# A change to a kernel

A Trainium2 kernel in raw Bass. Each change is traced through the code before it is run; then its result is given, and at the end why.

## The inputs

From the reference program:

~~~python
kernel_name = 'mk_gps_d2_gnn_r16_cf0e25'
~~~

The reference program's inputs, by name, type and shape:

~~~text
x: float32 [3125, 256]
src: int32 [100000]
dst: int32 [100000]
edge_weight: float32 [100000]
L0_gnn_eps: float32 [1]
L0_gnn_W1: float32 [256, 512]
L0_gnn_b1: float32 [512]
L0_gnn_W2: float32 [512, 256]
L0_gnn_b2: float32 [256]
L0_gnn_gamma: float32 [256]
L0_gnn_beta: float32 [256]
L0_mix_t: float32 [4]
L0_mix_w_qkv: float32 [256, 384]
L0_mix_mem_kv: float32 [2, 4, 32, 4]
L0_mix_w_out: float32 [128, 256]
L0_mix_b_out: float32 [256]
L0_mix_g_out: float32 [256]
L0_mix_g_pre: float32 [256]
L0_ffn_Wg: float32 [8, 256]
L0_ffn_bg: float32 [8]
L0_ffn_W1: float32 [8, 1024, 256]
L0_ffn_b1: float32 [8, 1024]
L0_ffn_W2: float32 [8, 256, 1024]
L0_ffn_b2: float32 [8, 256]
L1_gnn_W1: float32 [256, 256]
L1_gnn_b1: float32 [256]
L1_gnn_W2: float32 [256, 256]
L1_gnn_b2: float32 [256]
L1_mix_w_qkv: float32 [1536, 256]
L1_mix_w_out: float32 [256, 512]
L1_mix_b_out: float32 [256]
L1_ffn_Wr: float32 [256, 8]
L1_ffn_W1s: float32 [256, 1024]
L1_ffn_b1s: float32 [1024]
L1_ffn_W2s: float32 [1024, 256]
L1_ffn_b2s: float32 [256]
L1_ffn_W1p: float32 [8, 256, 1024]
L1_ffn_b1p: float32 [8, 1024]
L1_ffn_W2p: float32 [8, 1024, 256]
L1_ffn_b2p: float32 [8, 256]
~~~

## The kernel

This version passes the check below. Parts that the changes do not touch are left out, as marked.

~~~python
from contextlib import ExitStack
import concourse.bass as bass
from concourse import mybir
F32 = mybir.dt.float32
I32 = mybir.dt.int32
BF16 = mybir.dt.bfloat16
F32R = mybir.dt.float32r
ALU = mybir.AluOpType
ACT = mybir.ActivationFunctionType
AX = mybir.AxisListType.X
AXY = mybir.AxisListType.XY
N = 3125
D = 256
T = 25
G = 7
NP = T * 128
# ... lines 17 to 54 left out
def program(nc, ctx, a, out):
    at, sems = {}, {}
    def S(name):
        if name not in sems:
            sems[name] = ctx.enter_context(nc.semaphore(name))
        return sems[name]
# ... lines 61 to 75 left out
    XT = sb("XT", [128, 2, NP])
# ... lines 77 to 123 left out
    B = [b[:, :] for b in bankt]
# ... lines 125 to 147 left out
    def keys(t, o):
        return t[:, o:o + WINDOWS].bitcast(BF16).rearrange("p (w two) -> p w two", two=2)
    lo2, key2 = keys(DR, 1600), keys(DR, 0)
# ... lines 151 to 315 left out
    def keys_act(e):
        for f in range(FILLS):
            e.wait_ge(S("keyT"), f + 1)
            e.copy(lo2[:, windows_of(f), :], twice(fill_of(f))).then_inc(S("lo16"), 1)
# ... lines 320 to 332 left out
    def highs_act(e, f):
        e.wait_ge(S("keyT"), 2 * FILLS + f + 1)
        e.copy(parts2[f][:, :, 0, :], twice(part_of(f))).then_inc(S("lo16"), 1)
    def dve_step(f, k):
        return FILLS + 4 * (f // 2) + 2 * k + f % 2 + 1
    def act_step(f, k):
        return FILLS + 6 * (f // 2) + 2 * k + f % 2 + 1
    def rest_of(f):
        o = windows_of(f)
        return left[f][:, 0:o.stop - o.start]
    def first_rest_dve(e, f):
        e.wait_ge(S("lo16"), act_step(f, 0))
        e.tensor_tensor(rest_of(f), part_of(f), parts2[f][:, :, 0, 0], ALU.subtract).then_inc(S("key16"), 1)
    def mids_act(e, f):
        e.wait_ge(S("key16"), dve_step(f, 0))
        e.copy(parts2[f][:, :, 1, :], twice(rest_of(f))).then_inc(S("lo16"), 1)
    def second_rest_dve(e, f):
        e.wait_ge(S("lo16"), act_step(f, 1))
        e.tensor_tensor(rest_of(f), rest_of(f), parts2[f][:, :, 1, 0], ALU.subtract).then_inc(S("key16"), 1)
    def lows_act(e, f):
        e.wait_ge(S("key16"), dve_step(f, 1))
        e.copy(parts2[f][:, :, 2, :], twice(rest_of(f))).then_inc(S("lo16"), 1)
    st6 = small[:, 100:250].rearrange("p (t k) -> p t k", k=6)
    mv = small[:, 250:300].rearrange("p (t k) -> p t k", k=2)
    rstd = small[:, 300:325]
    nbias = small[:, 350:375]
    PAIRS = (T + 1) // 2
    def pair(p):
        return 2 * p, min(2, T - 2 * p)
    def add_pe(e, k, p, ready):
        t0, n = pair(p)
        ready(t0, n)
        if p >= 2:
            e.wait_ge(S("xadd"), PAIRS * (k // 2) + p - 1)
        for j in range(n):
            for c in range(2):
                t = e.transpose(B[4 + p % 2][:, j * D + c * 128:j * D + (c + 1) * 128],
                                (XT, H)[k // 2][:, c, (t0 + j) * 128:(t0 + j + 1) * 128], ident)
        t.then_inc(S("addT"), 1)
    def add_dve(e, k, p):
        t0, n = pair(p)
        e.wait_ge(S("addT"), PAIRS * (k // 2) + p + 1)
        e.tensor_tensor(X[:, t0:t0 + n, :], X[:, t0:t0 + n, :],
                        B[4 + p % 2][:, 0:n * D].rearrange("p (t d) -> p t d", d=D), ALU.add).then_inc(S("xadd"), 1)
        e.wait_ge(S("xadd"), PAIRS * (k // 2) + p + 1)
    def normed(k, g):
        return (2 * T + G) * k + 2 * (tiles_of(g)[-1] + 1) + g + 1
    def statistics_dve(e, k, g, ready):
        ts = tiles_of(g)
        n = normed(k, g) - 1 - 2 * len(ts)
        for t in ts:
            ready(t)
            e.bn_stats(st6[:, t, :], X[:, t, :]).then_inc(S("norm"), 1)
        for j, t in enumerate(ts):
            e.wait_ge(S("norm"), n + j + 1)
            e.bn_aggr(mv[:, t, :], st6[:, t, :]).then_inc(S("norm"), 1)
        e.wait_ge(S("norm"), n + 2 * len(ts))
    def norm_dve(e, k, ready, spare=None):
        for g in range(G):
            ts, i = tiles_of(g), G * k + g + 1
            o = slice(ts[0], ts[-1] + 1)
            statistics_dve(e, k, g, ready)
            e.tensor_scalar(rstd[:, o], mv[:, o, 1], 1.0, 1e-5, ALU.mult, ALU.add).then_inc(S("var"), 1)
            e.wait_ge(S("std"), i)
            e.reciprocal(rstd[:, o], rstd[:, o]).then_inc(S("norm"), 1)
            e.wait_ge(S("norm"), normed(k, g))
            e.scalar_tensor_tensor(nbias[:, o], mv[:, o, 0], -1.0, rstd[:, o], ALU.mult, ALU.mult).then_inc(S("nb"), 1)
            if g:
                turn_dve(e, k, g - 1)
            if spare is not None:
                spare(g)
        turn_dve(e, k, G - 1)
    def norm_act(e, k, spare=None):
        for g in range(G):
            ts, i = tiles_of(g), G * k + g + 1
            o = slice(ts[0], ts[-1] + 1)
            e.wait_ge(S("var"), i)
            e.sqrt(rstd[:, o], rstd[:, o]).then_inc(S("std"), 1)
            e.wait_ge(S("nb"), i)
            for t in ts:
                e.activation(XN[:, t, :], X[:, t, :], ACT.Identity, scale=rstd[:, t:t + 1],
                             bias=nbias[:, t:t + 1]).then_inc(S("xn"), 1)
            if g:
                turn_act(e, k, g - 1)
# ... lines 417 to 428 stand in the diff
                m = e.transpose(bk[:, j * 128:(j + 1) * 128], XN[:, t, c * 128:(c + 1) * 128], ident)
            m.then_inc(S("xT"), 1)
    BOTH = {1: (3, 4, 5, 6), 3: ()}
# ... lines 432 to 447 stand in the diff
        for t in tiles_of(g):
            for c in range(2):
                m = e.matmul(B[7][:, t * 8:t * 8 + 128].rearrange("p (r k) -> p r k", k=8), XT[:, c, t * 128:(t + 1) * 128],
                             wg[k // 2][:, c, :].unsqueeze(1).to_broadcast([128, 16, 8]),
                             start=(c == 0), stop=(c == 1), skip_group_check=True)
        if g == G - 1:
            m.then_inc(S("score"), 1)
    def warm_pe(e, bank, n):
        for _ in range(n):
            e.matmul(B[bank][:, 0:128], ident, tri, start=True, stop=True)
    def norm_pe(e, k, ready=None):
        for g in range(G):
            if ready is not None:
                for p in range(2 * g, min(2 * g + 2, PAIRS)):
                    add_pe(e, k, p, ready)
# ... lines 463 to 469 stand in the diff
        if ready is not None:
            scores_pe(e, k, G - 2)
            scores_pe(e, k, G - 1)
    def x_added(e, k):
        def ready(t):
            if t == 0 and k == 1:
                e.wait_ge(S("x_re"), 80)
            if t % 2 == 0:
                add_dve(e, k, t // 2)
        return ready
    def x_back(e):
        def ready(t):
            if t in BACK:
                e.wait_ge(S(f"sp{BACK.index(t)}"), 16)
        return ready
    class Group:
        def __init__(self, wide, base, space, n):
            self.wide, self.base, self.space, self.n = wide, base, space, n
        def rows_of_blocks(self, k):
            o = self.base + k * self.space
            return self.wide[:, o:o + (128 + k) * self.n].rearrange("p (t c) -> p t c", c=128 + k)
        def q(self):
            return self.rows_of_blocks(0)
        def k(self, n):
            return self.rows_of_blocks(1)[:, 0:n, 0:128]
        def one(self):
            return self.rows_of_blocks(2)[:, :, 128:129]
        def tile(self, i, k):
            o = self.base + k * self.space + (128 + k) * i
            return self.wide[:, o:o + 128 + (k == 2)]
        def qkv(self, i):
            o, s = self.base + 128 * i, self.space + i
            return self.wide[:, o:o + 3 * s].rearrange("p (k c) -> p k c", c=s)[:, :, 0:128]
    wide_r1 = nc.alloc_sbuf_tensor_at("wide_r1", [128, 4096], F32, offset=at["R1"])
    sections = [Group(wide_wb, 0, 2838, 22), Group(wide_r1, 2048, 388, 3)]
    QT = [sections[t // 22].tile(t % 22, 0) for t in range(T)]
    KT = [sections[t // 22].tile(t % 22, 1) for t in range(T)]
    VT = [sections[t // 22].tile(t % 22, 2) for t in range(T)]
    groups = [(sections[0].q()[:, 0:11, :], sections[0].k(22)[:, 0:11, :], 0, 11),
              (sections[0].q()[:, 11:22, :], sections[0].k(22)[:, 11:22, :], 11, 11),
              (sections[1].q(), sections[1].k(3), 22, 3)]
    sd = small[:, 300:350].rearrange("p (k t) -> p k t", k=2)
    rs = small[:, 832:857]
    grow = small[:, 325:350]
    qm, qd = small[:, 375:475], small[:, 475:575]
    km, kb, kmore = small[:, 575:703], small[:, 704:832], small[:, 100:228]
    k2 = small[:, 904:906]
    s2, r2 = small[:, 906:931], small[:, 931:956]
    cwo = yob[1][:, 0, :]
    qt = [SC[:, i, :] for i in range(2)]
    junk = [yob[0][:, 0, :], yob[0][:, 1, :], yob[1][:, 1, :], SC[:, 2, 0:D]]
    LENGTHS = {2: slice(0, 12), 4: slice(12, 20), 6: slice(20, T)}
    M0P_KMAX, M0P_KALL, M0P_CTX, M0P_MASKED, M0P_CWO = range(5)
    M0A_PLACES, M0A_KEXP, M0A_MEM = WG - COUNTED, WG - COUNTED + 1, WG - COUNTED + 5
    M0V_W, M0V_RS, M0V_GROW, M0V_REL, M0V_KMAX, M0V_DIAG, M0V_KSUB, M0V_MEM, M0V_MASKED, M0V_CTX, M0V_CWO = (
        0, 2, 5, 6, 7, 8, 9, 13, 14, 15, 16)
    HEAD_SCALE = 32 ** -0.5
    def rows_of(t):
        return 128 if t < T - 1 else LAST
    def full_of(t0, n):
        return n if t0 + n < T else n - 1
    def qk_bank(t):
        return B[4 + t % 4]
    def out_bank(t):
        return B[2 + 2 * (t // 4 % 2) + t % 4 // 2]
    def out_of(t):
        return out_bank(t)[:, t % 2 * D:(t % 2 + 1) * D]
    def tiles_evacuated(g):
        return range(4 * (g - 2), T if g == G - 1 else 4 * (g - 1)) if g >= 2 else range(0)
    def first_norm_dve(e, c):
        for g in range(G):
            ts, i = tiles_of(g), g + 1
            o = slice(ts[0], ts[-1] + 1)
            if g == 0:
                e.wait_ge(S("x_in0"), 16)
                e.wait_ge(S("set"), 4)
            if g == 3:
                e.wait_ge(S("x_in1"), 32)
            statistics_dve(e, 0, g, lambda t: None)
            c.add(e.tensor_scalar(sd[:, 1, o], mv[:, o, 1], 1.0, None, ALU.mult))
# ... lines 550 to 567 left out
        turn_dve(e, 0, G - 1)
# ... lines 569 to 585 left out
    def first_norm_act(e):
        for g in range(G):
            ts, i = tiles_of(g), g + 1
            o = slice(ts[0], ts[-1] + 1)
# ... lines 590 to 592 left out
            for t in ts:
# ... lines 594 to 597 left out
            for t in tiles_evacuated(g):
                if t == 4 * (G - 2):
                    turn_act(e, 0, G - 1)
# ... lines 601 to 606 left out
    def first_norm_pe(e):
        for g in range(G):
# ... lines 609 to 611 left out
        first_products_pe(e, G - 1)
    def first_products_pe(e, g):
        if g == 0:
            e.wait_ge(S("mix0_dve"), M0V_W + 2)
        e.wait_ge(S("xt0"), g + 1)
        e.wait_ge(S("xt1"), g + 1)
        for t in tiles_of(g):
            if t >= 4:
                e.wait_ge(S("qkv"), t - 3)
            e.matmul(qk_bank(t)[:, 0:384], XT[:, 0, t * 128:(t + 1) * 128], gw[:, 0, :], start=True, stop=False)
            e.matmul(qk_bank(t)[:, 0:384], XT[:, 1, t * 128:(t + 1) * 128], gw[:, 1, :], start=False, stop=True).then_inc(S("qk"), 1)
    def mix0_pe(e):
# ... lines 624 to 627 left out
        warm_pe(e, 2, 24)
# ... lines 629 to 641 left out
        for j in range(G + 1):
            if j < G:
# ... lines 644 to 648 left out
                for k, t in enumerate(tiles_of(j)):
# ... lines 650 to 658 left out
    def outs_pe(e, j):
# ... lines 660 to 662 left out
        for k, t in enumerate(tiles_of(j)):
# ... lines 664 to 674 left out
    def mix0_act(e):
# ... lines 676 to 681 left out
        for i, (_, k, t0, n) in enumerate(groups):
# ... lines 683 to 691 left out
        for j in range(G + 1):
            if j < G:
# ... lines 694 to 697 left out
                e.copy(qt[j % 2][:, 0:n], B[j % 2][:, 0:n]).then_inc(S("qt"), 1)
            if j == 0:
                continue
            ts = tiles_of(j - 1)
            for t in ts:
# ... lines 703 to 706 left out
            e.wait_ge(S("sq"), ts[-1] + 1)
            o = slice(ts[0], ts[-1] + 1)
# ... lines 709 to 744 left out
    def mix0_dve(e, c):
# ... lines 746 to 785 left out
        for j in range(G):
            ts = tiles_of(j)
            o = slice(ts[0], ts[-1] + 1)
# ... lines 789 to 792 left out
            for t0 in ts[::2]:
# ... lines 794 to 849 left out
    def hots_pe(e, n):
# ... lines 851 to 853 left out
        for w in octets(n):
            bk = B[w % 4]
            if w >= 4:
                e.wait_ge(S("wev"), w - 3)
            elif w < 2:
                e.wait_ge(S("qt"), G)
            else:
                e.wait_ge(S("xmix"), PAIRS)
            for q in range(4):
# ... lines 863 to 865 left out
                e.matmul(bk[:, o:o + 2 * KEYS], lo, key[:, 0:2 * KEYS], start=(q == 0), stop=False, skip_group_check=True)
                for p in (2, 3):
                    m = e.matmul(bk[:, o + KEYS:o + 2 * KEYS], lo, key[:, p * KEYS:(p + 1) * KEYS],
                                 start=False, stop=(q == 3 and p == 3), skip_group_check=True)
            m.then_inc(S("win"), 1)
    def hots_act(e, n):
        for w in octets(n):
# ... lines 873 to 882 left out
            for i, (to, name) in enumerate(((CNT, "cev"), (AWB, "wev"))):
                e.copy(to[b % 2][:, :, 8 * j:8 * j + 8].rearrange("p h (q r) -> p q h r", r=2), bank[:, :, i]).then_inc(S(name), 1)
# ... lines 885 to 903 left out
    def sums_pe(e, b, i):
        bk = B[4 + b % 2]
# ... lines 906 to 912 left out
        for h in range(T * i // 8, T * (i + 1) // 8):
            for x in (xnh, xnl):
                m = e.matmul(bk[:, 0:D], CNT[b % 2][:, h, :], x[:, h * D:(h + 1) * D],
# ... lines 916 to 918 left out
    def sums_act(e, b):
# ... lines 920 to 922 left out
        e.copy(sums[b % 2], B[4 + b % 2][:, 0:D]).then_inc(S("sev"), 1)
# ... lines 924 to 928 left out
    def sums_dve(e, b):
        n = columns_of(b)
        to = XT[:, :, 128 * b:128 * b + n]
# ... lines 932 to 940 left out
    def layer1_pe(e, q, hc):
# ... lines 942 to 950 left out
        for c in range(2):
            m = e.matmul(B[6 + hc // 2][:, hc % 2 * 256:hc % 2 * 256 + w], w1[:, c, hc * 128:(hc + 1) * 128], XT[:, c, o],
# ... lines 953 to 970 left out
    def layer2_act(e, q):
# ... lines 972 to 974 left out
        for c in range(2):
            e.activation(XT[:, c, o], B[6][:, c * 256:c * 256 + w], ACT.Identity, bias=b2c[:, c:c + 1]).then_inc(S("lay"), 1)
    def stats_dve(e, q):
        o = pair_cols(q)
        e.wait_ge(S("lay"), 6 * q + 6)
        for c in range(2):
            e.bn_stats(bst[:, c, q, :], XT[:, c, o.start:min(N, o.stop)]).then_inc(S("bst"), 1)
# ... lines 982 to 986 left out
    def layers_pe(e, b, i):
        for part, (later, at) in enumerate(PARTS_AT):
# ... lines 989 to 1001 left out
    def count_act(e):
        highs_act(e, 2)
        for b in range(T + 6):
            for i in range(8):
                if has_batch(b, i):
                    hots_act(e, 8 * b + i)
                if b == 0 and 1 <= i < 6:
                    if i == 1:
                        e.wait_ge(S("fold"), 2 * WG)
                    e.copy(xnh[:, fifth(i - 1)], xn_all[:, fifth(i - 1)]).then_inc(S("xnh"), 1)
# ... lines 1012 to 1025 left out
    def count_dve(e, d):
# ... lines 1027 to 1058 left out
        for j in range(SHARED_BANDS):
            h = XT[:, 1, fives(j)]
# ... lines 1061 to 1064 left out
    def count_pool(e):
# ... lines 1066 to 1070 left out
        with e.Else():
# ... lines 1072 to 1076 left out
            e.tensor_scalar(XT[:, :, :], XT[:, :, :], epsc, None, ALU.mult).then_inc(S("xts"), 1)
            e.wait_ge(S("xts"), 3)
            with e.Fori(0, EDGES) as i:
                s, d = ends(e, i)
                for c in range(2):
                    e.dma_start(XT[:, c, bass.ds(d, 1)], XD[bass.ds(s, 1), c * 128:(c + 1) * 128].rearrange("o p -> p o"),
# ... lines 1083 to 1125 left out
    def band_act(e, j):
        for c in range(1 if j < SHARED_BANDS else 2):
            h = XT[:, c, fives(j)]
# ... lines 1129 to 1194 left out
    def route_act(e, L):
# ... lines 1196 to 1213 left out
        e.copy(r.probT, B[7][0:2 * T + 1, 384:512]).then_inc(S("probs"), 1)
# ... lines 1215 to 1422 left out
    wbr2, xtr, drr = rounded("WB", 2 * PC, P1 + P2), rounded("XT", 2 * PC), rounded("DR", PC)
    r1r, war, scr = rounded("R1", 2 * PC), rounded("wa", PC), rounded("SC", 4 * TS)
    xt_all = XT[:, :, :].rearrange("p c n -> p (c n)")
# ... lines 1426 to 1466 left out
    def load_sp(e, L, half, u, i):
# ... lines 1468 to 1471 left out
        for k, (f, t) in enumerate(span[half]):
# ... lines 1473 to 1508 left out
    def parts_act(e, L, half, u, pieces=(0, 1)):
# ... lines 1510 to 1512 left out
        for k in pieces:
# ... lines 1514 to 1520 left out
            e.copy(h[:, k * HID:(k + 1) * HID], wraw[half][k][:, 0:HID]).then_inc(name, 1)
        if 1 not in pieces:
            return
        e.copy(b, wraw[half][1][:, HID:]).then_inc(name, 1)
# ... lines 1525 to 1580 left out
    def turned_act(e, L, i):
# ... lines 1582 to 1585 left out
        e.copy(xh_, B[4]).then_inc(S("xs"), 1)
# ... lines 1587 to 1637 left out
        if_used(e, L, i, lambda: second_dve(e, L, i), lambda: owed(e, "yd", tile_of(L, i), 1))
    def first_pe(e, L, f, u, w):
# ... lines 1640 to 1642 left out
        for hp in range(4):
            if f:
                e.wait_ge(S("act1"), 4 * (f - 1) + hp + 1)
            for q in range(2):
                hc = 2 * hp + q
                for c in range(2):
                    for n, (p, x) in enumerate(((wh, xh_), (wh, xl_), (wl, xh_))):
# ... lines 1650 to 1652 left out
    def second_pe(e, L, f, u, w):
# ... lines 1654 to 1659 left out
        bk = B[5 + f % 2]
        for s in range(w // 128):
            for hc in range(8):
                for n, (x, p) in enumerate(((hh, wh), (hh, wl), (hl, wh))):
                    m = e.matmul(bk[:, s * D:(s + 1) * D], x[:, hc * w + s * 128:hc * w + (s + 1) * 128],
# ... lines 1665 to 1677 left out
    def slots_pe(e, L):
        turned_pe(e, L, 0)
        for i in range(NSLOT):
# ... lines 1681 to 1692 left out
            if i == 0 and L == 0:
                warm_pe(e, 5, 10)
# ... lines 1695 to 1763 left out
    def shared_x(i):
        return XT[:, :, i * TS:i * TS + shared_w(i)]
# ... lines 1766 to 1775 left out
        e.tensor_tensor(xv, xv, b2.unsqueeze(1).to_broadcast([128, n, D]), ALU.add).then_inc(S("yd"), 1)
# ... lines 1777 to 1808 left out
    xth, xtl = (v.rearrange("p (c n) -> p c n", c=2) for v in (hr_[:, :], XNr[:, :]))
    kvh, kvl = (piece(wbr2, i).rearrange("p (c n) -> p c n", c=2) for i in range(2))
# ... lines 1811 to 1823 left out
    def key_bank(t):
        return B[t % 4]
    def value_bank(t):
        return B[4 + t % 3]
    def cols_of(g):
        return slice(g * 512, min((g + 1) * 512, NP))
    def key_weights_act(e):
        e.wait_ge(S("centred"), 2)
        for c in range(2):
            e.copy(kvh[:, c], wkv[:, c]).then_inc(S("high1"), 1)
    def key_weights_dve(e):
        for i in range(2):
            e.wait_ge(S("high1"), 0 + i + 1)
            e.tensor_tensor(kvl[:, i], wkv[:, i], kvh[:, i].bitcast(F32), ALU.subtract).then_inc(S("low1"), 1)
    def split_act(e, g):
        e.wait_ge(S("xt0"), 2 * G + g + 1)
        e.wait_ge(S("xt1"), 2 * G + g + 1)
        for c in range(2):
            e.copy(xth[:, c, cols_of(g)], XT[:, c, cols_of(g)]).then_inc(S("high1"), 1)
    def split_dve(e, g):
        for k in range(2):
            e.wait_ge(S("high1"), 2 + 2 * g + k + 1)
            e.tensor_tensor(xtl[:, k, cols_of(g)], XT[:, k, cols_of(g)], xth[:, k, cols_of(g)].bitcast(F32),
                            ALU.subtract).then_inc(S("low1"), 1)
    def mix1_act(e):
        for t in range(T + 2):
            if t >= 2:
                _, g8 = norms_of(t - 2)
                e.wait_ge(S("kvnorm"), t - 1)
                e.sqrt(g8, g8).then_inc(S("kvroot"), 1)
            if t >= T:
                continue
            sq = sqbuf[t % 2]
            if t >= 2:
                e.wait_ge(S("kvsum"), t - 1)
            for c2, bk in enumerate((key_bank(t), value_bank(t))):
                e.wait_ge(S("kvm"), 2 * t + c2 + 1)
                e.activation(sq[:, c2 * 512:(c2 + 1) * 512], bk, ACT.Square).then_inc(S("kvsq"), 1)
            if t >= 4:
                e.wait_ge(S("dots"), t - 3)
            e.copy(kvbuf[t % 4][:, 512:1024], value_bank(t)).then_inc(S("vals"), 1)
            if t % 4 == 0 and t + 4 < T:
                split_act(e, t // 4 + 1)
    def mix1_dve(e, c):
        for t in range(T + 2):
            if t >= 2:
                _, g8 = norms_of(t - 2)
                e.wait_ge(S("kvroot"), t - 1)
                c.add(e.reciprocal(g8, g8))
                if t >= 6:
                    e.wait_ge(S("dots"), t - 5)
                c.wait()
                e.tensor_tensor(kvbuf[(t - 2) % 4][:, 0:512].rearrange("p (g d) -> p g d", d=64),
                                key_bank(t - 2).rearrange("p (g d) -> p g d", d=64),
                                g8.unsqueeze(2).to_broadcast([128, 8, 64]), ALU.mult).then_inc(S("keys"), 1)
            if t >= T:
                continue
            v16, g8 = norms_of(t)
            if t >= 4:
                e.wait_ge(S("keys"), t - 3)
            e.wait_ge(S("kvsq"), 2 * t + 2)
            e.tensor_reduce(v16, sqbuf[t % 2].rearrange("p (g d) -> p g d", d=64), AX, ALU.add).then_inc(S("kvsum"), 1)
            e.wait_ge(S("kvsum"), t + 1)
            c.add(e.tensor_scalar(v16, v16, 1.0 / 64, 1e-5, ALU.mult, ALU.add))
            c.wait()
            e.tensor_tensor(g8, v16[:, 0:8], v16[:, 8:16], ALU.mult).then_inc(S("kvnorm"), 1)
            if t % 4 == 0 and t + 4 < T:
                split_dve(e, t // 4 + 1)
        for t in range(3):
            project_low(e, 0, t)
        e.wait_ge(S("dots"), T)
        e.scalar_tensor_tensor(bd, dt4, 1.0 / N, mask64.unsqueeze(1).to_broadcast([128, 4, 128]),
                               ALU.mult, ALU.mult).then_inc(S("mixed_dve"), 1)
        for t in range(3, 5):
            project_low(e, 0, t)
        for i in range(2):
            e.wait_ge(S("mixed_pe"), MIXP_RJ + i + 1)
            e.tensor_copy(rj[:, 2 * i:2 * i + 2, :], B[RJ_BANKS[i]].rearrange("p (j n) -> p j n", j=2)).then_inc(S("mixed_dve"), 1)
        for t in range(5, 8):
            project_low(e, 0, t)
        e.wait_ge(S("mixed_pe"), MIXP_MW + 1)
        e.tensor_copy(mw, B[MW_BANK].rearrange("p (c n) -> p c n", c=2)).then_inc(S("mixed_dve"), 1)
        biases_dve(e, c)
        for t in range(8, T):
            project_low(e, 0, t)
        for t in range(T):
            e.wait_ge(S("mixed_pe"), MIXP_OUT + t + 1)
            e.tensor_tensor(X[:, t, :], X[:, t, :], out_bank1(t)[:, 0:D], ALU.add).then_inc(S("mixed_dve"), 1)
            e.wait_ge(S("mixed_dve"), MIXV_OUT + 2 * (t + 1) - 1)
# ... lines 1913 to 1923 stand in the diff
                for j in range(4):
                    m = e.matmul(dt4[:, j, :], kb_[0:r, 512 + j * 128:512 + (j + 1) * 128], kb_[0:r, j * 128:(j + 1) * 128],
                                 start=(t == 3 and j == 0), stop=(t == T + 2), skip_group_check=True)
                m.then_inc(S("dots"), 1)
# ... lines 1928 to 1945 stand in the diff
        e.wait_ge(S("w_o"), 32)
        for j in range(4):
            m = e.matmul(B[RJ_BANKS[j // 2]][:, j % 2 * D:(j % 2 + 1) * D], bd[:, j, :], wo1[:, j, :],
                         start=(j % 2 == 0), stop=(j % 2 == 1), skip_group_check=True)
            if j % 2:
                m.then_inc(S("mixed_pe"), 1)
        for t in range(5, 8):
            project_tile_pe(e, 0, t)
        e.wait_ge(S("mixed_dve"), MIXV_RJ + 2)
        for c in range(2):
            for j in range(4):
                m = e.matmul(B[MW_BANK][:, c * D:(c + 1) * D], wq[:, j, c * 128:(c + 1) * 128], rj[:, j, :],
                             start=(c == 0 and j == 0), stop=(j == 3), skip_group_check=True)
        m.then_inc(S("mixed_pe"), 1)
        for t in range(8, T):
            project_tile_pe(e, 0, t)
        e.wait_ge(S("mixed_dve"), MIXV_MW + 1)
        for t in range(T):
            if t >= 3:
                e.wait_ge(S("mixed_dve"), MIXV_OUT + 2 * (t - 2) - 1)
            bk = out_bank1(t)
            e.matmul(bk[:, 0:D], XT[:, 0, t * 128:(t + 1) * 128], mw[:, 0, :], start=True, stop=False)
            e.matmul(bk[:, 0:D], XT[:, 1, t * 128:(t + 1) * 128], mw[:, 1, :], start=False, stop=True).then_inc(S("mixed_pe"), 1)
    b9 = small[:, 964:968].rearrange("p (k c) -> p k c", k=2)
    wbr = rounded("wb_", D)
    lows = ([war[:, i * D:(i + 1) * D] for i in range(4)] + [r1r[:, i * D:(i + 1) * D] for i in range(16)]
            + [war[:, i * D:(i + 1) * D] for i in range(4, 8)] + [wbr[:, :]])
    highs = [XNr[:, t * D:(t + 1) * D] for t in range(T)]
    cs = [SC[:, i, 0:PW] for i in range(2)]
    NW = PB * T
    def conv_source(k):
        return (XT, H)[k]
    def convolved_to(n):
        return 2 * min((n + PW - 1) // PW, PB)
    def last_in(p):
        return max(g for g in range(PB) if g % 4 == p)
    def project_tile_pe(e, k, t):
        src, bk = conv_source(k), project_bank(k, t)
        if k:
            if t >= 6:
                e.wait_ge(S("lows"), T * k + t - 5)
            else:
                e.wait_ge(S("cfree"), 2 * last_in(t // 2) + 2)
            e.wait_ge(S("conv"), convolved_to((t + 1) * 128))
        elif t >= 5:
            e.wait_ge(S("lows"), t - 4)
        elif t < 3:
            e.wait_ge(S("vals"), T - 2 + t)
        for c in range(2):
            m = e.matmul(bk[:, 0:D], src[:, c, t * 128:(t + 1) * 128], gc[k][:, c, :], start=(c == 0), stop=(c == 1))
        m.then_inc(S("proj"), 1)
    def project_act(e, k):
        e.wait_ge(S("dinv"), 1)
        for t in range(T):
            e.wait_ge(S("proj"), T * k + t + 1)
            e.activation(highs[t], project_bank(k, t)[:, 0:D], ACT.Copy, scale=dcol[:, t:t + 1]).then_inc(S("highs"), 1)
    def project_low(e, k, t):
        if t == 0:
            e.wait_ge(S("dinv"), 1)
        e.wait_ge(S("highs"), T * k + t + 1)
        e.scalar_tensor_tensor(lows[t], project_bank(k, t)[:, 0:D], dcol[:, t:t + 1], highs[t].bitcast(F32),
                               ALU.mult, ALU.subtract).then_inc(S("lows"), 1)
    def split_w(m):
        return SPLIT[m % PR][:, 0:PW], SPLIT[m % PR][:, PW:2 * PW]
    def weights_landed(m):
        return 16 * (m // PR + 1)
    def conv_sp(e, k):
        if k == 0:
            wait_aw(e)
            e.wait_ge(S("fill"), 16 * NF)
            e.wait_ge(S("settled"), 1)
        for n in range(NW):
            m = NW * k + n
            band, st = divmod(n, T)
            if m >= PR:
                e.wait_ge(S("wlow"), m - PR + 1)
            e.dma_start(RAW[m % PR], AW[st * 128:(st + 1) * 128, band * PW:(band + 1) * PW]).then_inc(S(f"ab{m % PR}"), 16)
    def own_columns(n):
        band, st = divmod(n, T)
        return max(128 * st, band * PW), min(128 * st + 128, (band + 1) * PW)
# ... lines 2026 to 2040 left out
    def weight_high(e, m):
# ... lines 2042 to 2046 left out
        e.copy(split_w(m)[0], RAW[m % PR]).then_inc(S("whigh"), 1)
# ... lines 2048 to 2076 left out
        return B[2 * ((PB * k + band) % 4) + ch]
    def conv_pe(e, k):
        for band in range(PB):
            if band >= 4:
                e.wait_ge(S("cfree"), 2 * (PB * k + band - 3))
            if k == 0 and band in (0, 1, 3):
                e.wait_ge(S("mixed_dve"), MIXV_OUT + 2 * (T - (2, 3, None, 1)[band] + 1) - 1)
            for st in range(T):
                m = NW * k + band * T + st
                if band == 0:
                    e.wait_ge(S("lows"), T * k + st + 1)
                e.wait_ge(S("wlow"), m + 1)
                ah, al = split_w(m)
                for c in range(2):
                    o = slice(c * 128, (c + 1) * 128)
                    for i, (x, y) in enumerate(((highs, ah), (highs, al), (lows, ah))):
                        mm_ = e.matmul(conv_bank(k, band, c)[:, 0:PW], x[st][:, o], y,
                                       start=(st == 0 and i == 0), stop=(st == T - 1 and i == 2))
                mm_.then_inc(S("wmm"), 1)
    def biases_dve(e, c):
        c.add(e.tensor_scalar(b9[:, 0, :], gb1, 0.9, None, ALU.mult))
        c.add(e.tensor_scalar(b9[:, 1, :], gb2, 0.9, None, ALU.mult))
        c.add(e.memset(H[:, :, PB * PW:NP], 0.0))
        c.wait()
    def h_convolved(e):
        def ready(t0, n):
            e.wait_ge(S("conv"), 2 * PB + convolved_to((t0 + n) * 128))
        return ready
    def x_ready(e, k):
        def ready(t):
            e.wait_ge(S("xadd"), PAIRS * (k // 2) + t // 2 + 1)
        return ready
    def xn_ready(e, k):
        def ready(t):
            e.wait_ge(S("xn"), T * k + t + 1)
        return ready
    def sp_program(e):
        early_sp(e)
        e.wait_ge(S("qk"), T)
        store_sp(e, XD, XN, "xd_out", xn_ready(e, 0))
        zero_sp(e)
        late_sp(e)
        for g in range(5):
            e.wait_ge(S("xmix"), (5 * g + 4) // 2 + 1)
            e.dma_start(Y[g * 640:(g + 1) * 640, :].rearrange("(t p) d -> p t d", p=128),
                        X[:, 5 * g:5 * g + 5, :]).then_inc(S(f"x_out{g // 3}"), 16)
        weights_out_sp(e)
        reload_sp(e)
        weights_sp(e)
        store_sp(e, Y, X, "y_out", x_ready(e, 1))
        store_sp(e, XD, XN, "xd_out", xn_ready(e, 1))
        begin_sp(e, 0)
        slots_sp(e, 0)
        fetch_sp(e)
        roots_sp(e)
        e.wait_ge(S("dots"), T)
        conv_sp(e, 0)
        conv_sp(e, 1)
        e.wait_ge(S("wmm"), 2 * NW)
        load_sp(e, 1, 0, SHARED, None)
        load_sp(e, 1, 1, SHARED, None)
        store_sp(e, XD, XN, "xd_out", xn_ready(e, 3))
        between(e, iter(()), lambda i: None, lambda: begin_sp(e, 1), lambda i: shared_sp(e, i))
        slots_sp(e, 1)
        wait_out(e)
        wait_all_added(e, 1)
    def act_program(e):
        def shared_weights_act(g):
            if 1 <= g <= 4:
                parts_act(e, 1, (g - 1) // 2, SHARED, ((g - 1) % 2,))
        loads_act(e)
        windows_act(e)
        first_norm_act(e)
        mix0_act(e)
        count_act(e)
        bn_act(e)
        norm_act(e, 1, lambda g: later_bands_act(e, g))
        finish(route_act(e, 0))
        parts_act(e, 0, 0, 0)
        e.wait_ge(S("slots"), 1)
# ... lines 2157 to 2163 stand in the diff
        project_act(e, 1)
        conv_act(e, 1)
        norm_act(e, 3, shared_weights_act)
        def begin():
            e.wait_ge(S("slots"), 3)
            parts_act(e, 1, 0, use_of(1, 0))
        steps = route_act(e, 1)
        next(steps)
        next(steps)
        between(e, steps, lambda i: first_act(e, 1, NSLOT + i, SHARED, shared_w(i)), begin, lambda i: None)
        slots_act(e, 1)
    def pool_program(e):
        windows_pool(e)
        degrees_pool(e)
        count_pool(e)
        e.wait_ge(S("xd_out"), 160)
        e.wait_ge(S("fill"), 16 * NF)
        gather_pool(e, 0, 0)
        slots_pool(e, 0, lambda: e.wait_ge(S("y_out"), 80))
        own_edges_pool(e, 0)
        own_edges_pool(e, 1)
        between(e, iter(()), lambda i: None, lambda: gather_pool(e, 1, 0), lambda i: None)
        slots_pool(e, 1, lambda: wait_out(e))
    def dve_program(e):
        c = Chain(e, S("chain"))
        sets_dve(e, c)
        windows_dve(e, c)
        first_norm_dve(e, c)
        mix0_dve(e, c)
        count_dve(e, c)
        norm_dve(e, 1, x_added(e, 1))
        finish(route_dve(e, 0, c))
        parts_dve(e, 0, 0, 0)
# ... lines 2197 to 2203 stand in the diff
            project_low(e, 1, t)
        conv_dve(e, 1, c)
        norm_dve(e, 3, x_added(e, 3))
        parts_dve(e, 1, 0, SHARED)
        halves_dve(e, shared_x(0), NSLOT, TS)
        steps = route_dve(e, 1, c)
        next(steps)
        next(steps)
        parts_dve(e, 1, 1, SHARED)
        def tile(i):
            first_dve(e, 1, NSLOT + i, shared_w(i))
            if i + 1 < SHT:
                halves_dve(e, shared_x(i + 1), NSLOT + i + 1, shared_w(i + 1))
        between(e, steps, tile, lambda: parts_dve(e, 1, 0, use_of(1, 0)), lambda i: shared_dve(e, i))
        slots_dve(e, 1, c)
    def pe_program(e):
        first_norm_pe(e)
        mix0_pe(e)
        count_pe(e)
        e.wait_ge(S("wev"), OCTETS)
        warm_pe(e, 0, 18)
        norm_pe(e, 1, h_scaled(e))
        warm_pe(e, 6, 26)
        finish(route_pe(e, 0))
        warm_pe(e, 6, 50)
        slots_pe(e, 0)
        warm_pe(e, 7, 50)
        norm_pe(e, 2)
        mix1_pe(e)
        conv_pe(e, 0)
        for t in range(T):
            project_tile_pe(e, 1, t)
        conv_pe(e, 1)
        e.wait_ge(S("cfree"), 2 * (PB + 5))
        warm_pe(e, 6, 14)
        norm_pe(e, 3, h_convolved(e))
        warm_pe(e, 6, 30)
        def tile(i):
            first_pe(e, 1, NSLOT + i, SHARED, shared_w(i))
            if i == 0:
                warm_pe(e, 6, 10)
        steps = route_pe(e, 1)
        next(steps)
        next(steps)
        between(e, steps, tile, lambda: None,
                lambda i: second_pe(e, 1, NSLOT + i, SHARED, shared_w(i)))
        slots_pe(e, 1)
    block = ctx.enter_context(nc.Block())
    @block.sync
    def _(e):
        sp_program(e)
    @block.scalar
    def _(e):
        act_program(e)
    @block.gpsimd
    def _(e):
        pool_program(e)
    @block.vector
    def _(e):
        dve_program(e)
    @block.tensor
    def _(e):
        pe_program(e)
def _layout(i):
    import numpy as np
    f = {k: np.asarray(v) for k, v in i.items()}
    def flat(v, pad):
        return np.concatenate([v, np.asarray(pad, v.dtype)])
    def pcol(v):
        return v.reshape(-1, 128).T
    def pack(w1, b1, w2, b2):
        n = w1.shape[0]
        return np.concatenate([
            w1.reshape(n, 2, 128, HID).transpose(0, 2, 1, 3).reshape(n, 128, 2 * HID),
            b1.reshape(n, 8, 128).transpose(0, 2, 1),
            w2.reshape(n, 8, 128, D).transpose(0, 2, 1, 3).reshape(n, 128, 8 * D),
            np.broadcast_to(b2[:, None, :], (n, 128, D))], axis=2)
    k = np.arange(128)
    window = np.arange(WG)[None, :] * 128 + k[:, None]
    dst = flat(f["dst"], NP + np.arange(EP - EDGES))
# ... lines 2284 to 2327 left out
~~~

## The check

Each version is built for the chip and then run in the instruction-level simulator with its race detector on. The run must end, and the outputs must be finite and agree with the reference within bounds. A version can fail by a data race, a semaphore race, a deadlock, NaN or inf, wrong values, a read of memory that it has not written, or a refusal by the build. The simulator fills memory that was never written with NaN and refuses most reads of bytes that still belong to an earlier tile.

## Change 1, to the kernel above

~~~diff
--- before.py
+++ after.py
@@ -417,12 +417,15 @@
             if spare is not None:
                 spare(g)
         turn_act(e, k, G - 1)
+    def turn_bank(k, g, c):
+        return B[(3, 7)[c]] if k == 2 else B[(2 * g + c) % 4]
     def turn_pe(e, k, g):
         ts = tiles_of(g)
         for c in range(2):
-            bk = B[(2 * g + c) % 4]
-            if g >= 2:
-                e.wait_ge(S(f"xt{c}"), G * k + g - 1)
+            bk = turn_bank(k, g, c)
+            deep = 1 if k == 2 else 2
+            if g >= deep:
+                e.wait_ge(S(f"xt{c}"), G * k + g - deep + 1)
             for j, t in enumerate(ts):
                 if c == 0:
                     e.wait_ge(S("xn"), T * k + t + 1)
@@ -432,16 +435,16 @@
     def turn_act(e, k, g):
         ts = tiles_of(g)
         e.wait_ge(S("xT"), 2 * (G * k + g) + 1)
-        e.copy(XT[:, 0, ts[0] * 128:(ts[-1] + 1) * 128], B[2 * g % 4][:, 0:len(ts) * 128]).then_inc(S("xt0"), 1)
+        e.copy(XT[:, 0, ts[0] * 128:(ts[-1] + 1) * 128], turn_bank(k, g, 0)[:, 0:len(ts) * 128]).then_inc(S("xt0"), 1)
         if g in BOTH.get(k, ()):
             e.wait_ge(S("xT"), 2 * (G * k + g) + 2)
-            e.copy(XT[:, 1, ts[0] * 128:(ts[-1] + 1) * 128], B[(2 * g + 1) % 4][:, 0:len(ts) * 128]).then_inc(S("xt1"), 1)
+            e.copy(XT[:, 1, ts[0] * 128:(ts[-1] + 1) * 128], turn_bank(k, g, 1)[:, 0:len(ts) * 128]).then_inc(S("xt1"), 1)
     def turn_dve(e, k, g):
         if g in BOTH.get(k, ()):
             return
         ts = tiles_of(g)
         e.wait_ge(S("xT"), 2 * (G * k + g) + 2)
-        e.tensor_copy(XT[:, 1, ts[0] * 128:(ts[-1] + 1) * 128], B[(2 * g + 1) % 4][:, 0:len(ts) * 128]).then_inc(S("xt1"), 1)
+        e.tensor_copy(XT[:, 1, ts[0] * 128:(ts[-1] + 1) * 128], turn_bank(k, g, 1)[:, 0:len(ts) * 128]).then_inc(S("xt1"), 1)
     def scores_pe(e, k, g):
         e.wait_ge(S("xt0"), G * k + g + 1)
         e.wait_ge(S("xt1"), G * k + g + 1)
@@ -463,7 +466,10 @@
             if g:
                 turn_pe(e, k, g - 1)
             if ready is None:
-                warm_pe(e, 7, 6)
+                if g < 5:
+                    warm_pe(e, 6, 6)
+                else:
+                    keys_values_pe(e, g - 5)
             if ready is not None and g >= 2:
                 scores_pe(e, k, g - 2)
         turn_pe(e, k, G - 1)
@@ -1913,11 +1919,26 @@
             e.tensor_tensor(X[:, t, :], X[:, t, :], bout1, ALU.add).then_inc(S("mixed_dve"), 1)
             if t % 4 == 3 and t // 4 < PR - 1:
                 weight_low(e, t // 4)
+    EARLY = 2
+    def keys_values_pe(e, t):
+        if t == 0:
+            e.wait_ge(S("low1"), 2)
+        if t % 4 == 0:
+            e.wait_ge(S("low1"), 2 + 2 * (t // 4) + 2)
+        for c2, bk in enumerate((key_bank(t), value_bank(t))):
+            if c2 == 0 and t >= 4:
+                e.wait_ge(S("keys"), t - 3)
+            if c2 == 1 and t >= 3:
+                e.wait_ge(S("vals"), t - 2)
+            for c in range(2):
+                for n, (x, w) in enumerate(((xth, kvh), (xth, kvl), (xtl, kvh))):
+                    m = e.matmul(bk, x[:, c, t * 128:(t + 1) * 128], w[:, c, c2 * 512:(c2 + 1) * 512],
+                                 start=(c == 0 and n == 0), stop=(c == 1 and n == 2))
+            m.then_inc(S("kvm"), 1)
     def mix1_pe(e):
         e.wait_ge(S("xt0"), 3 * G)
         e.wait_ge(S("xt1"), 3 * G)
-        e.wait_ge(S("low1"), 0 + 2)
-        for t in range(T + 3):
+        for t in range(EARLY, T + 3):
             if t >= 3:
                 r, kb_ = rows_of(t - 3), kvbuf[(t - 3) % 4]
                 e.wait_ge(S("keys"), t - 2)
@@ -1928,18 +1949,7 @@
             if t >= T:
                 project_tile_pe(e, 0, t - T)
                 continue
-            if t % 4 == 0:
-                e.wait_ge(S("low1"), 2 + 2 * (t // 4) + 2)
-            for c2, bk in enumerate((key_bank(t), value_bank(t))):
-                if c2 == 0 and t >= 4:
-                    e.wait_ge(S("keys"), t - 3)
-                if c2 == 1 and t >= 3:
-                    e.wait_ge(S("vals"), t - 2)
-                for c in range(2):
-                    for n, (x, w) in enumerate(((xth, kvh), (xth, kvl), (xtl, kvh))):
-                        m = e.matmul(bk, x[:, c, t * 128:(t + 1) * 128], w[:, c, c2 * 512:(c2 + 1) * 512],
-                                     start=(c == 0 and n == 0), stop=(c == 1 and n == 2))
-                m.then_inc(S("kvm"), 1)
+            keys_values_pe(e, t)
         for t in range(3, 5):
             project_tile_pe(e, 0, t)
         e.wait_ge(S("mixed_dve"), MIXV_BD + 1)
@@ -2157,7 +2167,7 @@
         e.wait_ge(S("xd_out"), 160)
         slots_act(e, 0)
         key_weights_act(e)
-        norm_act(e, 2, lambda g: split_act(e, 0) if g == G - 1 else None)
+        norm_act(e, 2, lambda g: split_act(e, 0) if g == 4 else None)
         mix1_act(e)
         project_act(e, 0)
         conv_act(e, 0)
@@ -2197,7 +2207,7 @@
         centre_dve(e, c)
         slots_dve(e, 0, c)
         key_weights_dve(e)
-        norm_dve(e, 2, x_back(e), lambda g: split_dve(e, 0) if g == G - 1 else None)
+        norm_dve(e, 2, x_back(e), lambda g: split_dve(e, 0) if g == 4 else None)
         mix1_dve(e, c)
         conv_dve(e, 0, c)
         for t in range(T):
~~~

### Trace

1. The hunks, in order.
- `turn_bank`: for k == 2 the transposes go to banks 3 (c=0) and 7 (c=1), otherwise to `(2*g+c)%4` as before. `turn_pe` gets `deep`, 1 for k == 2, and waits on `xt0`/`xt1`.
- `turn_act` and `turn_dve` read through `turn_bank`.
- `norm_pe` with `ready is None` (k = 2): `warm_pe(e, 6, 6)` for g < 5 instead of bank 7, then `keys_values_pe(e, 0)` and `(e, 1)` at g = 5, 6.
- `keys_values_pe` is lifted from `mix1_pe`; it uses key banks t%4, value banks 4+t%3, and `low1`, `keys`, `vals`, `kvm`.
- `mix1_pe` starts at t = EARLY = 2 and loses its own `low1 >= 2` wait.
- `split_act` and `split_dve` of group 0 move from g = 6 to g = 4 in norm 2; they touch `xth` (`hr_`), `xtl` (`XNr`), `high1` and `low1`.

2. Turn counts, with G = 7 and groups of four tiles (the last holding tile 24, as the four-tile pattern of `tiles_evacuated` suggests). For k = 2, `turn_pe(0)` has no `xt` wait. g = 1 waits `xt0 >= 14+1-1+1 = 15`, the copy of turn 0. g = 3 waits 17 and g = 6 waits 20. Each is the copy of the preceding turn from the same bank, so the single buffer per c is guarded. For other k, `g - deep + 1 = g - 1`, the old value. This closes.

3. Does depth 1 deadlock? PE `turn_pe(1)` runs at g = 2 and needs `xt0 >= 15` from `turn_act(0)`, reached at ACT g = 1 after group 1's `xn`, and needing only `xT` of turn 0. DVE does `turn_dve(0)` at g = 1. At the end, `turn_pe(6)` needs `xt` 20 from turn 5, which both engines issue at their g = 6, before turn 6. `BOTH` has no key 2, so DVE always supplies `xt1`. No cycle.

4. First writes of banks 3 and 7 by the transposes. `turn_pe(0)` first waits `xn >= 2T+1 = 51`. That increment comes from ACT after `slots_act`, and ACT waited `nb`, which DVE produces after `slots_dve`. Older readers of either bank on those engines are therefore ordered ahead. Bank 7 also held PE's own `warm_pe(e, 7, 50)`; the Trainium skill's TensorE page says matmuls complete in program order.

5. Does the earlier split overwrite XN that is still needed? `xtl` is `XNr` seen as `(c n)`, c = 2, n = 3200. Group 0 takes flat elements 0..511 (XN tiles 0 and 1) and 3200..3711 (tiles 12, 13 and 14, since tile 12 starts at 3072 and tile 14 at 3584). Tiles 12 to 14 belong to turn 3. `spare(4)` follows `turn_dve(e, 2, 3)`, which waits `xT >= 2*(14+3)+2 = 36`, so PE has read all those tiles. ACT still writes tiles 20 to 24 afterwards, flat 5120 upwards, which is disjoint. The SP stores from XN printed here take norms 0, 1 and 3, not 2. The move to 4 is exactly late enough; 3 would not be.

6. Are the split's inputs ready? `split_act(0)` waits `xt0` and `xt1 >= 15`, raised at g = 1 of the two engines. `split_dve` waits `high1 >= 3` and `4`, after ACT's two weight copies and two split copies. `high1` comes only from ACT and `low1` only from DVE in the printed lines, each in unchanged order. The layout of `hr_` is left out; its writer only moves from g = 6 to g = 4, and both lie behind the `xt` waits.

7. `keys_values_pe(0)` at PE g = 5 waits `low1 >= 2`, then `2+0+2 = 4`. DVE reaches 4 at its g = 4, needing PE only up to turn 3, issued at PE g = 4. So PE's stop at g = 5 ends. t = 1 at g = 6 has no wait and reads columns 128..255, also within group 0. `mix1_pe` resumes at t = 2; t = 4 waits `low1 >= 6`, met by `split_dve(1)` in `mix1_dve` at t = 0. The removed `low1 >= 2` survives inside the new function.

8. Banks of the early products: t = 0 writes 0 and 4, t = 1 writes 1 and 5. The turns use 3 and 7, so ACT and DVE read other banks at that time. Old slot readers of 0, 1, 4 and 5 are behind the `xn` waits that PE met at g = 1. At t = 2 banks 2 and 6 are written, at t = 3 bank 3, after `xt0 >= 21`; t = 3's value bank is 4, guarded by `vals >= 1`. The bank of `dt4` is left out; if it is 7, `xt1 >= 21` guards it. `kvm` rises in the same order, so `kvm >= 2*t + c2 + 1` still means the same product.

9. The remaining access is the warm-up at g = 0. In `norm_pe(e, 2)` with g = 0, `ready is None` skips `add_pe`, `if g:` skips the turn, and `warm_pe(e, 6, 6)` is the first instruction, with no wait inside it. PE's preceding lines are `slots_pe(e, 0)` and `warm_pe(e, 7, 50)`, and the latter waits for nothing.
Who still reads bank 6? `second_pe` has `bk = B[5 + f % 2]`, so of any two consecutive tiles one output lies in bank 6. A PSUM result has to leave through ACT or DVE; `second_dve(e, L, i)` is the slot consumer, paired with the `yd` count.
The old warm-up went to bank 7, outside the pair 5, 6, and so did the fifty matmuls after the slots; the one at g = 0 now enters the pair.

10. Can another wait order it? PE's first wait in norm 2 is in `turn_pe(0)` at g = 1, after the g = 0 warm-up. A double-buffer wait in `second_pe` would cover tile f-2 when f is issued; it cannot cover the final output. If the last used tile is odd, its evacuation from bank 6 has no later PE wait in the printed lines. If it is even, the bank 6 output is one tile older and could be covered by PE's wait for the next hidden layer, depending on the DVE order. NSLOT, the waits of `second_pe` and the tail of `slots_pe` are left out, so this does not close. Fifty matmuls of delay are not an ordering. The Trainium skill's PSUM page warns that a TensorE write and a VectorE read in one bank and quadrant collide even at other columns, and that hardware does not arbitrate.

11. Weighing. Turn depth, XN reuse, `low1` counts and the early key and value banks close on printed lines. The one open place is the g = 0 `warm_pe(e, 6, 6)`: a write to an expert-output bank with no printed wait after `second_pe`. It would be an unordered PSUM access against the evacuation of bank 6. It is possible rather than certain, since the parity of the last used slot and the left-out tail of `slots_pe` could remove it. No other fault competes with it. The forecast is a data race, with a pass nearly as likely.

Verdict before the run: it fails with a data race (chance of passing: 48 in 100).

### Result

The version failed with a data race.

~~~text
PsumBankConflict: PSUM bank conflict (core 0): PE WRITE(bank6) and the earlier DVE READ(bank6) both use PSUM bank 6, partitions 0-31, and nothing orders them: the earlier instruction is DVE instruction #1530 and engine PE is only synchronized with DVE instructions through #1527.
Prior Instruction I-15857 : DVE TensorTensor wait:S[late0]>=32 out=[dt.float32@yo1_set:[[512, 128], [1, 512]]] in=[dt.float32@bank6_set:[[512, 128], [1, 512]], dt.float32@rows_set+256:[[776, 128], [0, 2], [1, 256]]] op=AluOpType.add  update:S[yd]++1
Current Instruction I-31284 :  PE Matmult out=[dt.float32@bank6_set:[[512, 128], [1, 128]]] in=[dt.float32@CB_set+128:[[721, 128], [1, 128]], dt.float32@CB_set:[[721, 128], [1, 128]]] start_tensor_calc=True stop_tensor_calc=True tile_size=(128, 128) tile_position=(0, 0) 
~~~

## Trying a fix

Steps 9 and 10 found it. PE WRITE(bank6) is `warm_pe(e, 6, 6)` at g = 0; DVE #1530, which raises `yd`, still reads bank 6, and PE is ordered only through #1527. Only g = 0 precedes the first `xn` wait, so only it needs bank 7 back.

~~~diff
--- before.py
+++ after.py
@@ -468,5 +468,5 @@
             if ready is None:
                 if g < 5:
-                    warm_pe(e, 6, 6)
+                    warm_pe(e, 6 if g else 7, 6)
                 else:
                     keys_values_pe(e, g - 5)
~~~

At g = 0 the warm-up returns to the bank that the passing version used there. From g = 1 it follows `turn_pe(0)`, whose `xn >= 51` wait puts PE behind the slot readers of bank 6. Bank 7's next use is a transpose of PE itself, which overwrites the warm-up's output. No count or space changes. The remaining risk is a fault that the stopped run hid in the earlier split or the early products; the trace's counts for these hold, so a pass is likely. Chance of passing: 90 in 100.

The patched version passed the check.

The pass confirms that the g = 0 warm-up was the unordered write, and that the warm-ups from g = 1 in bank 6 are ordered; the patched version was not run on a chip. It cures the fault by moving the write off the bank still being read, and adds no wait. The turns, the earlier split and the early products all stay. Given up is one bank for all five warm-ups. A PE wait for the last slot evacuation before the g = 0 warm-up would also order the two, but the count for it rests on left-out lines.

## Why change 1 failed

The deciding rule comes from the Trainium skill's PSUM page: a TensorE write and a VectorE read of one bank and quadrant must be ordered, since the hardware neither arbitrates nor stalls; an overlap raises an error and can corrupt the read. Before the change the filler stayed in bank 7, which `second_pe` never uses. Whether the fifty matmuls of delay would hide the fault on a chip is not run.

The trace in hindsight. Steps 9 and 10 decided it, and they hold. Step 10 left the case open on the parity of the last used slot, with NSLOT, the waits of `second_pe` and the tail of `slots_pe` left out; the message settles that a bank 6 read remains uncovered, three DVE instructions past the last one PE is synchronized with. Step 4's ordering argument also fits the patched version, whose warm-ups from g = 1 use bank 6 behind the same wait and pass. Step 8's guess about the bank of `dt4` is not settled by a printed line.

To carry over. When a matmul, filler or not, changes PSUM bank, find the last reads and writes of the new bank by the other engines in the quadrants it writes, and an ordering that puts PE behind each before the first such matmul; matmuls issued in between are delay and give no ordering.
